# A change to a kernel

A Trainium2 kernel in raw Bass. Each change is traced through the code before it is run; then its result is given, and at the end why.

## The inputs

From the reference program:

~~~python
kernel_name = 'mk_conv_seq_d1_conv_nhwc64_566d78'
_drawn_inputs = setup_inputs
def setup_inputs(seed: int = 0):
    np.random.seed(seed)
    _w = jnp.asarray
    def _rec_inputs():
        import jax
        import jax.numpy as jnp
        _gk = jax.random.key(seed)
        x = 7.22e-05 + 1 * jax.random.normal(jax.random.fold_in(_gk, 1), (8, 128, 128, 64), jnp.float32)
        return x
    x = _rec_inputs()
    def _L0_conv_setup():
        import jax, jax.numpy as jnp
        import numpy as np
        KR = 3
        def _neighborhood(x):
            B, H, W, C = x.shape
            xp = jnp.pad(x, ((0, 0), (1, 1), (1, 1), (0, 0)))
            views = [xp[:, 1 + i:1 + i + H, 1 + j:1 + j + W, :] for i in (-1, 0, 1) for j in (-1, 0, 1)]
            return jnp.stack(views, axis=3)
        def _conv(x, w, b):
            return jax.lax.conv_general_dilated(x, w, window_strides=(1, 1), padding='SAME', dimension_numbers=('NHWC', 'HWIO', 'NHWC')) + b
        key = jax.random.key(seed)
        ks = jax.random.split(key, 10)
        B, H, W, D = (8, 128, 128, 64)
        g = lambda k, shape, fan: jax.random.normal(k, shape, jnp.float32) * np.float32(1.0 / np.sqrt(fan))
        return {'x': jax.random.normal(ks[0], (B, H, W, D), jnp.float32), 'Q_P': g(ks[1], (D, D), D), 'K_P': g(ks[2], (D, D), D), 'V_P': g(ks[3], (D, D), D), 'ff1_kernel': g(ks[4], (3, 3, D, D), 9 * D), 'ff1_bias': jax.random.normal(ks[5], (D,), jnp.float32) * 0.01, 'ff2_kernel': g(ks[6], (3, 3, D, 2 * D), 9 * D), 'ff2_bias': jax.random.normal(ks[7], (2 * D,), jnp.float32) * 0.01, 'ff3_kernel': g(ks[8], (3, 3, 2 * D, D), 9 * 2 * D), 'ff3_bias': jax.random.normal(ks[9], (D,), jnp.float32) * 0.01}
    _L0_conv_all = _L0_conv_setup()
    _L0_conv_in = {k: v for k, v in _L0_conv_all.items() if k in ('Q_P', 'K_P', 'V_P', 'ff1_kernel', 'ff1_bias', 'ff2_kernel', 'ff2_bias', 'ff3_kernel', 'ff3_bias', )}
    del _L0_conv_all
    return {
        "x": x,
        "L0_conv_Q_P": _L0_conv_in["Q_P"],
        "L0_conv_K_P": _L0_conv_in["K_P"],
        "L0_conv_V_P": _L0_conv_in["V_P"],
        "L0_conv_ff1_kernel": _L0_conv_in["ff1_kernel"],
        "L0_conv_ff1_bias": _L0_conv_in["ff1_bias"],
        "L0_conv_ff2_kernel": _L0_conv_in["ff2_kernel"],
        "L0_conv_ff2_bias": _L0_conv_in["ff2_bias"],
        "L0_conv_ff3_kernel": _L0_conv_in["ff3_kernel"],
        "L0_conv_ff3_bias": _L0_conv_in["ff3_bias"],
    }
def setup_inputs(seed=0):
    import zlib
    import numpy as np
    out = dict(_drawn_inputs(seed))
    spreads = {}
    factors = {'L0_conv_ff1_bias': 21.716, 'L0_conv_ff2_bias': 8.0, 'L0_conv_ff3_bias': 8.0}
    for name, (base, spread) in spreads.items():
        noise = np.random.default_rng([zlib.crc32(name.encode()), seed]).standard_normal(out[name].shape)
        drawn = base * np.exp(spread * noise) if base else spread * noise
        out[name] = jnp.asarray(drawn.astype(out[name].dtype))
    for name, factor in factors.items():
        out[name] = (out[name] * factor).astype(out[name].dtype)
    return out
~~~

## The kernel

This version passes the check below. Parts that the changes do not touch are left out, as marked.

~~~python
from contextlib import ExitStack
import concourse.bass as bass
from concourse import mybir
import numpy as np
F32 = mybir.dt.float32
F32R = mybir.dt.float32r
BF16 = mybir.dt.bfloat16
ALU = mybir.AluOpType
ACT = mybir.ActivationFunctionType
AX_X = mybir.AxisListType.X
IMAGES, H, W, C = 8, 128, 128, 64
PAIRS = IMAGES // 2
BAND = 8
BANDS = H // BAND
STEPS = BANDS + 1
ALL_STEPS = PAIRS * STEPS
PATCH = 8
HALO = PATCH + 2
KEYS = HALO * HALO
PATCHES = W // PATCH
GROUP = 4
GROUPS = PATCHES // GROUP
HALF = PATCHES // 2
WP = W + 2
WT = W // 2
RP = BAND // 2
RUN = PAIRS * BANDS
LOADS = RUN + 1
FINAL = RUN + 1
FIRST = 0
DRAIN, LAST = BANDS, BANDS + 1
NEG = -3.0e38
FULL = slice(0, 128)
LOWER, UPPER = slice(0, C), slice(C, 128)
STREAMS = (2, 1, 0, 3)
PARTS = (slice(1, 3), slice(0, 4, 3))
CONV1, CONV3, ODD, EVEN = range(4)
FILLS = 12
ACT_READS, DVE_READS, RELUS = 5, 9, 3
def fill_of(which, j):
    return j if which == CONV3 else 4 + 2 * j + (which == EVEN)
def bank_of(which, j):
    return j if which == CONV3 else 2 * j + (which == EVEN)
V, MIX, ASK = 1, 2, 3
def pairs1(k):
    return (0, 1) if k == DRAIN else (0, RP)
def pairs2(k):
    return (0, 1) if k == DRAIN else (0, RP)
def pairs3(k):
    return (0, 2) if k == LAST else (0, RP)
def pairs(which, k):
    return (pairs1, pairs3, pairs2, pairs2)[which](k)
def new_slots(which, k):
    return {CONV1: 1, ODD: 1, EVEN: 2}[which] if k == DRAIN else RP
def build(nc, x_bands, x_keys, qt2, kt, vbd, w1, w2, w3, b1, b2, b3, window, eye, eye16, out):
    with ExitStack() as ctx:
        def sb(name, shape, dt):
            return ctx.enter_context(nc.sbuf_tensor(name, shape, dt))
        def pb(name, shape):
            return ctx.enter_context(nc.psum_tensor(name, shape, F32))
        def sem(name):
            return ctx.enter_context(nc.semaphore(name))
# ... lines 63 to 65 left out
        v_sb = sb("v_sb", [128, 128], F32)
# ... lines 67 to 69 left out
        w3f = sb("w3f", [128, 4, 4, 128], F32)
        bias = sb("bias", [128, 3], F32)
        window_sb = sb("window_sb", [128, KEYS], BF16)
        eye_sb = sb("eye_sb", [128, 128], F32)
        eye16_sb = sb("eye16_sb", [128, 128], BF16)
# ... lines 75 to 101 left out
        dodd = sb("dodd", [128, RP + 2, 4, 2, WT], F32)
        deven = sb("deven", [128, RP + 1, 4, 2, WT], F32)
        xc_of, xs_of = [xc], [xs]
        for t, lo in ((deven, 1), (dodd, 2)):
            flat = t[:, lo:lo + RP].rearrange("c s m i w -> c (s m i w)")
            xc_of.append(flat[:, 0:HALO * WP].rearrange("c (r w) -> c r w", w=WP))
            xs_of.append(flat[:, HALO * WP:HALO * WP + BAND * W // 2].rearrange("c (r w) -> c r w", w=W // 2))
        d_new = {CONV1: du, ODD: dodd[:, 2:RP + 2], EVEN: deven[:, 1:RP + 1]}
        at = 0
        raws = []
        for slots in (2, 2, 4, 4):
            n = slots * 3 * 128
            raws.append(work[:, at:at + n].rearrange("c (s t n) -> c s t n", s=slots, t=3))
            at += n
        half1 = work[:, at:at + 512].rearrange("c (i s n) -> c i s n", i=2, s=2)
        half2, half3 = (work[:, at + n:at + n + 512].rearrange("c (s n) -> c s n", s=4) for n in (512, 1024))
        w2_mid = dodd[:].rearrange("c s m i w -> c (s m i w)")[:, 0:1024].rearrange("c (m s n) -> c m s n", m=2, s=4)
        conv_banks = pb("conv_banks", [128, 4, 512])
        side_banks = pb("side_banks", [128, 4, 512])
        near_banks, far_banks = side_banks[:, 0:2], side_banks[:, 2:4]
        r_banks, first_banks = conv_banks[:, 2:4], conv_banks[:, 0:2]
        score_banks = (far_banks, near_banks)
        def conv2_bank(which, j):
            return conv_banks[:, bank_of(which, j)] if j < 2 else side_banks[:, 2 * (which == EVEN) + j % 2]
        const_in = sem("const_in")
        w1_in = sem("w1_in")
        w2_in = sem("w2_in")
        w3_in = sem("w3_in")
        w1_stage = [sem(f"w1{i}_stage") for i in range(2)]
        w2_stage = sem("w2_stage")
        w3_stage = sem("w3_stage")
        w1_ready = sem("w1_ready")
        w2_ready = sem("w2_ready")
        w3_ready = sem("w3_ready")
        zeroed = sem("zeroed")
        pool_zeroed = sem("pool_zeroed")
        qk_done = sem("qk_done")
        qk_ready = sem("qk_ready")
        xc_in = sem("xc_in")
        xk_in = sem("xk_in")
        xr_in = sem("xr_in")
        early_in = [sem(f"early{b}_in") for b in (1, 2)]
        first_xk_in = sem("first_xk_in")
        qk_in = sem("qk_in")
# ... lines 146 to 163 left out
        act_read = sem("act_read")
        dve_read = sem("dve_read")
# ... lines 166 to 171 left out
        out_ready = sem("out_ready")
# ... lines 173 to 178 left out
        def schedule(eng, step):
            def pair(p, last=False):
                g0 = p * BANDS
                step(g0 + 1, p, 1, g0 + 2, 0, ASK)
                with eng.Fori(0, (BANDS - 2) // 2 - (2 if last else 0)) as h:
                    for j in range(2):
                        step(g0 + h * 2 + (2 + j), p, 2 + j, g0 + h * 2 + (3 + j), 1 - j, ASK)
# ... lines 186 to 190 left out
            for n, att in enumerate((ASK, MIX, V, 0)):
                G = RUN - 4 + n
                step(G, PAIRS - 1, 2 + n % 2, G + 1, 1 - n % 2, att)
            step(RUN, PAIRS - 1, DRAIN, RUN, 0, 0)
        def filled(G, which, j):
            return G * FILLS + (fill_of(which, j) + 1)
        def act_reads(G, which, behind=0, image=1):
            n = {CONV1: 1 + image, CONV3: 3, ODD: 4, EVEN: 5}[which]
            return G * ACT_READS + (n + ACT_READS - ACT_READS * behind - (2 if G is FINAL else 0))
        def middle_read(G, which, behind=0, image=1):
            n = {CONV1: 1 + image, CONV3: 4, ODD: 6, EVEN: 7}[which]
            return G * DVE_READS + (n + DVE_READS - DVE_READS * behind - (3 if G is FINAL else 0))
        def outer_read(G, which, behind=0):
            n = {CONV1: 3, CONV3: 5, ODD: 8, EVEN: 9}[which]
            return G * DVE_READS + (n + DVE_READS - DVE_READS * behind - (3 if G is FINAL else 0))
        def half1_done(G, k, image):
            return G * 8 + (4 if k == DRAIN else 2 * image + 2)
        def relus(G, which, behind=0):
            return G * RELUS + ({CONV1: 1, ODD: 2, EVEN: 3}[which] - RELUS * behind)
        def parts(G, part, behind=0):
            return G * 2 + (part + 1 + 2 - 2 * behind)
        def carries(k, b):
            return b * 96 - {DRAIN: 0, LAST: 96}.get(k, 48)
        def streams_of(raw, mid):
            return (0, raw[:, :, 0]), (1, mid[:, 0]), (2, mid[:, 1]), (3, raw[:, :, 2])
# ... lines 216 to 224 left out
        def split_weights(engine, wait, raw, wh, wl, mid, stage):
            wait(stage, 3)
            for m, g in streams_of(raw, mid):
                last = engine.tensor_copy(wh[:, m], g)
            last.then_inc(stage, 1)
            wait(stage, 4)
            for m, g in streams_of(raw, mid):
                last = engine.tensor_tensor(wl[:, m], g, wh[:, m].bitcast(F32), ALU.subtract)
            return last
        def whole_weights(engine, wait, raw, wf, half, stage):
            g0, g1, g2 = (raw[:, :, t] for t in range(3))
            engine.tensor_tensor(half, g0, g2, ALU.add).then_inc(stage, 1)
            wait(stage, 1)
            engine.tensor_tensor(wf[:, 1], half, g1, ALU.add)
            engine.tensor_tensor(wf[:, 2], half, g1, ALU.subtract).then_inc(stage, 1)
            wait(stage, 2)
            engine.tensor_copy(wf[:, 0], g0)
            engine.tensor_scalar(wf[:, 3], g2, -1.0, None, ALU.mult)
            return engine.tensor_scalar(wf[:, 1:3], wf[:, 1:3], 0.5, None, ALU.mult)
        @block.sync
        def _(sp):
            def load_xc(b, xc=xc, xc_in=xc_in):
                sp.dma_start(xc[:], x_bands[b]).then_inc(xc_in, 16)
            def load_xs(b, xs=xs, xs_in=xs_in):
                for rows, image in ((LOWER, UPPER), (UPPER, LOWER)):
                    sp.dma_start(xs[rows], x_bands[b][image, 1:1 + BAND, 1 + W // 2:1 + W]).then_inc(xs_in, 16)
            def load_xk(b, xk=xk, xk_in=xk_in):
                sp.dma_start(xk[:], x_keys[b]).then_inc(xk_in, 16)
            def load_xr(b):
                for i in range(2):
                    for odd, rows in ((i, LOWER), (1 - i, UPPER)):
                        sp.dma_start(xr[rows, :, i],
                                     x_bands[b][i * C:i * C + C, 1 + odd:1 + BAND:2, 1:1 + W]).then_inc(xr_in, 16)
            def keep(to, at, par, lo):
                for i, rows, image in ((0, FULL, FULL), (1, LOWER, UPPER), (1, UPPER, LOWER)):
                    sp.dma_start(kept[rows, to, at:at + 2, i],
                                 tf[image, par, lo:lo + 2, i, 1:1 + W]).then_inc(carried, 16)
            def keep_first(to, par):
                keep(to, 2, par, 0)
            def keep_last(to, par):
                keep(to, 0, par, 2)
            load_xc(0)
            load_xs(0)
            sp.dma_start(raws[0], w1).then_inc(w1_in, 16)
            for rows, other in ((LOWER, UPPER), (UPPER, LOWER)):
                sp.dma_start(raws[1][rows], w1[other]).then_inc(w1_in, 16)
            load_xk(0, first_xk, first_xk_in)
            sp.wait_ge(pool_zeroed, 1)
            load_xs(1, xs_of[1], early_in[0])
            load_xc(1, xc_of[1], early_in[0])
            load_xr(0)
            load_xs(2, xs_of[2], early_in[1])
            load_xc(2, xc_of[2], early_in[1])
            load_xk(1)
            sp.dma_start(raws[2], w2).then_inc(w2_in, 16)
            sp.dma_start(raws[3], w3).then_inc(w3_in, 16)
            sp.wait_ge(scores_done, 8)
            load_xs(3)
            load_xc(3)
            sp.wait_ge(t_ready, 1)
            load_xr(1)
            keep_first(1, 0)
            sp.wait_ge(mixed, 4)
            load_xk(2)
            slots = out.rearrange("c g s i w -> c (g s) i w")
            def store(G, p, k):
                lo, hi = pairs3(k)
                sp.wait_ge(out_ready, G + 1)
                first = (G + p) * RP
                if k == 1:
                    to = slots[:, bass.ds(first - RP, 12)].rearrange("c (n s) i w -> c n s i w", s=6)[:, :, 0:2]
                    sp.dma_start(to, sums[CONV3].rearrange("c (n s) i w -> c n s i w", n=2)).then_inc(sent, 16)
                else:
                    sp.dma_start(slots[:, bass.ds(first, hi - lo)], sums[CONV3][:, lo:hi]).then_inc(sent, 16)
            def step(G, p, k, b, par, att):
# ... lines 300 to 311 left out
                sp.wait_ge(tile_done, filled(G, CONV3, 3))
                sp.dma_start(dodd[:, 0:2], dodd[:, RP:RP + 2]).then_inc(v_kept, 16)
                sp.dma_start(deven[:, 0:1], deven[:, RP:RP + 1]).then_inc(v_kept, 16)
                if p is not None:
                    store(G, p, k)
                else:
                    sp.wait_ge(out_ready, G + 1)
                if k != DRAIN:
                    keep_last(k % 2, k % 2)
# ... lines 321 to 337 left out
        def _(pe):
            def await_r(b):
                pe.wait_ge(xc_in, b * 16 - 16)
                pe.wait_ge(xs_in, b * 32 - 32)
            def r_product(b, xc=xc, xs=xs):
                near, far = xc[:, 1:1 + BAND, 1:65], xs[:]
                for n, band, done, swap in ((0, near, r_done[0], False), (1, far, r_done[1], True)):
                    for rows in (LOWER, UPPER):
                        to = (UPPER if rows is LOWER else LOWER) if swap else rows
                        bank = r_banks[to, n].rearrange("c (a r s) -> c a r s", r=PATCH, s=PATCH)
                        nc.tensor.matmul(bank, qk[rows],
                                         band[rows].rearrange("c r (a s) -> c a r s", s=PATCH),
                                         start=True, stop=True).then_inc(done, 1)
            banks = [[both[:, n, 0:GROUP * KEYS].rearrange("q (a n) -> q a n", n=KEYS) for n in range(2)]
                     for both in score_banks]
            def masks(half):
                mask = window_sb[:].rearrange("q (o n) -> q o n", o=1).broadcast_to([128, GROUP, KEYS])
                for n, swap in ((0, False), (1, True)):
                    for rows in (LOWER, UPPER):
                        to = (UPPER if rows is LOWER else LOWER) if swap else rows
                        nc.tensor.matmul(banks[half][n][to], eye16_sb[rows, rows], mask[rows], start=True, stop=False)
            def scores(b, half, xc=xc):
                for a in range(GROUP):
                    for n, swap in ((0, False), (1, True)):
                        patch = half * HALF + n * GROUP + a
                        for rows in (LOWER, UPPER):
                            to = (UPPER if rows is LOWER else LOWER) if swap else rows
                            mm = nc.tensor.matmul(banks[half][n][to, a], rq[rows, patch],
                                                  xc[rows, :, patch * PATCH:patch * PATCH + HALO],
                                                  start=False, stop=a == GROUP - 1)
                            if a == GROUP - 1:
                                mm.then_inc(scores_done, 1)
            def turn(b, half):
                for a in range(HALF):
                    for n, rows in enumerate((LOWER, UPPER)):
                        last = nc.tensor.transpose(score_banks[half][0:KEYS, n, a * C:(a + 1) * C],
                                                   prob[rows, 2 * half + a // GROUP, a % GROUP], eye_sb[rows, rows])
                        if a == HALF - 1:
                            last.then_inc(turned, 1)
            def mix(b, half, banks=far_banks, xk=xk):
                if half == 0 and b is not FIRST:
                    pe.wait_ge(xk_in, b * 16)
                pe.wait_ge(probt_ready, b * 2 + (half + 1))
                for a in range(HALF):
                    patch = half * HALF + a
                    for i, image in enumerate((LOWER, UPPER)):
                        last = nc.tensor.matmul(banks[image, half, a * C:(a + 1) * C], xk[:, patch, image],
                                                probt[:, half, i if a < GROUP else 1 - i, a], start=True, stop=True)
                last.then_inc(mixed, 1)
            def v_product(b, banks=near_banks):
                moving = y[:].rearrange("c a (r s) -> c a r s", s=PATCH)
                for odd in range(2):
                    for i, image in ((1, UPPER), (0, LOWER)):
                        to = UPPER if odd != i else LOWER
                        bank = banks[to, i].rearrange("c (a r s) -> c a r s", r=RP, s=PATCH)
                        mm = nc.tensor.matmul(bank, v_sb[image, image], moving[image, :, odd::2], start=True, stop=True)
                        mm.then_inc(v_done, 1)
# ... lines 395 to 404 left out
            def wholes(k, outer, first, ahead=None):
                for i in range(2):
                    for n, m in enumerate((0, 3) if outer else (2, 1)):
                        if ahead and n == i == 1:
                            ahead()
                        for o in ((0,) if k == DRAIN else (0, 1)):
                            tap1(k, i, m, n, FULL, o, o, first and n == 0, n == 1 and (k == DRAIN or not first))
            def quarters(k, outer, first):
                for n, m in enumerate((0, 3) if outer else (2, 1)):
                    for i, rows, o in ((0, LOWER, 0), (0, UPPER, 1), (1, UPPER, 0), (1, LOWER, 1)):
                        if o == 1 or k != DRAIN:
                            tap1(k, i, m, n, rows, o, 1 - o, n == 0 and (first or k == DRAIN), n == 1 and not first)
            def conv3_tile(G, k, j, ahead=None):
                if j == 0:
                    pe.wait_ge(dve_read, middle_read(RUN, EVEN) if G is FINAL else middle_read(G, CONV1, image=0))
                elif j == 1 and G is not FINAL:
                    pe.wait_ge(dve_read, middle_read(G, CONV1))
                elif j == 2 and G is not FINAL:
                    pe.wait_ge(dve_read, outer_read(G, CONV1))
                lo, hi = pairs3(k)
                m, part = STREAMS[j], j // 2
# ... lines 426 to 458 left out
            def begin2(G, k, j, b, att):
                if j == 0:
                    pe.wait_ge(act_read, act_reads(G, CONV3))
                    pe.wait_ge(dve_read, middle_read(G, CONV3))
                    pe.wait_ge(du_high, G * 2 + 1)
                elif j == 1:
                    pe.wait_ge(dve_read, outer_read(G, CONV3))
                elif j == 2:
                    if att == ASK:
# ... lines 468 to 491 left out
                    odd = tap2(k, ODD, j, LOWER, 1, w, d, False, n == 2)
                    even = tap2(k, EVEN, j, UPPER, 0, w, d, False, n == 2)
                odd.then_inc(tile_done, 1)
                even.then_inc(tile_done, 1)
            pe.wait_ge(qk_in, 32)
            nc.tensor.matmul(near_banks[:, 0, 0:C], qt_sb[:], kt_sb[:], start=True, stop=True).then_inc(qk_done, 1)
            pe.wait_ge(qk_ready, 1)
            pe.wait_ge(xc_in, 16)
            pe.wait_ge(xs_in, 32)
            def masked_scores(b):
                for half in range(2):
                    masks(half)
                    scores(b, half, xc_of[b])
            def turns(b):
                for half in range(2):
                    pe.wait_ge(prob_ready, b * 2 + (half + 1))
                    turn(b, half)
            r_product(0)
            pe.wait_ge(const_in, 16 * 7)
            pe.wait_ge(r_ready, 2)
            masked_scores(0)
            pe.wait_ge(early_in[0], 48)
            r_product(1, xc_of[1], xs_of[1])
            turns(0)
            pe.wait_ge(first_xk_in, 16)
            mix(FIRST, 0, first_banks, first_xk)
            mix(FIRST, 1, first_banks, first_xk)
            pe.wait_ge(probt_ready, 2)
            pe.wait_ge(r_ready, 4)
            masked_scores(1)
            pe.wait_ge(y_ready, 2)
            v_product(0, first_banks)
            pe.wait_ge(early_in[1], 48)
            r_product(2, xc_of[2], xs_of[2])
            turns(1)
            pe.wait_ge(probt_ready, 4)
            pe.wait_ge(r_ready, 6)
            masked_scores(2)
            pe.wait_ge(t_ready, 1)
            mix(1, 0, first_banks)
            mix(1, 1, first_banks)
            pe.wait_ge(w1_ready, 1)
            pe.wait_ge(dt_done, 2)
            pe.wait_ge(y_ready, 4)
            await_r(3)
            def await_next(G, b, att):
                if G is not RUN:
                    pe.wait_ge(dve_read, middle_read(G, EVEN))
                    if att:
                        pe.wait_ge(dt_done, b * 2 + 2)
                    else:
                        pe.wait_ge(t_kept, G * 16 + 32)
                    if att == ASK:
                        await_r(b + 3)
            def await_v(G, b, att):
                if att:
                    pe.wait_ge(dve_read, outer_read(G, EVEN, 1))
                    pe.wait_ge(y_ready, b * 2 + 2)
                if att == ASK:
                    pe.wait_ge(r_ready, b * 2 + 6)
            def await_turn(b, half):
                if half == 0:
                    pe.wait_ge(y_ready, b * 2 + 4)
                pe.wait_ge(prob_ready, b * 2 + (half + 5))
            def values_and_scores(b, att):
                if att:
                    v_product(b)
                if att == ASK:
                    masks(0)
                    scores(b + 2, 0)
                    pe.wait_ge(t_ready, b + 1)
                    pe.sem_inc(phase_begun)
                    masks(1)
                    scores(b + 2, 1)
            def first_step(b):
                G, k = FIRST, 0
                r_product(b + 2)
                wholes(k, False, True)
                quarters(k, False, False)
                pe.wait_ge(r_ready, b * 2 + 6)
                wholes(k, True, True)
                quarters(k, True, False)
                pe.wait_ge(w2_ready, 1)
                for _ in range(4):
                    pe.sem_inc(tile_done)
                turns(2)
                pe.wait_ge(probt_ready, 6)
                values_and_scores(b, ASK)
                for j in range(2):
                    begin2(G, k, j, b, ASK)
                    go_on2(G, k, j)
                for j in range(2):
                    end2(G, k, j)
                pe.wait_ge(exp_done, b * GROUPS + (2 * GROUPS + 2))
                mix(b + 1, 0)
                mix(b + 1, 1)
                pe.wait_ge(y_ready, b * 2 + 4)
                turns(b + 2)
                for j in (2, 3):
                    begin2(G, k, j, b, ASK)
                    go_on2(G, k, j)
                pe.wait_ge(w3_ready, 1)
                end2(G, k, 2)
                end2(G, k, 3, lambda: await_next(G, b, ASK))
            def step(G, k, b, att):
# ... lines 597 to 604 left out
                else:
                    quarters(k, False, True)
                    if att:
                        pe.wait_ge(dve_read, outer_read(G, ODD, 1))
                        pe.wait_ge(y_ready, b * 2 + 2)
                        pe.sem_inc(phase_begun)
                        v_product(b)
                    if att == ASK:
                        pe.wait_ge(dve_read, outer_read(G, EVEN, 1))
                        pe.wait_ge(r_ready, b * 2 + 5)
                        pe.sem_inc(phase_begun)
# ... lines 616 to 652 left out
            def pair(g0, last=False):
                step(g0 + 1, 1, g0 + 2, ASK)
                with pe.Fori(0, BANDS - 2 - (3 if last else 0)) as h:
                    step(g0 + h + 2, 2, g0 + h + 3, ASK)
# ... lines 657 to 667 left out
        def _(act):
            def exps(b, g):
                act.wait_ge(max_done, b * 2 + (g // 2 + 1))
                for a in range(GROUP):
                    last = nc.scalar.activation(prob[:, g, a], score_banks[g // 2][:, g % 2, a * KEYS:(a + 1) * KEYS],
                                                ACT.Exp, bias=negmax[:, g, a:a + 1],
                                                accum_out=expsum[:, g, a:a + 1])
                last.then_inc(exp_done, 1)
            def keep_y(b, half, banks=far_banks):
                act.wait_ge(mixed, b * 2 + (half + 1))
                nc.scalar.copy(y[:, half * HALF:half * HALF + HALF],
                               banks[:, half].rearrange("c (a n) -> c a n", n=C)).then_inc(y_ready, 1)
            def keep_r(b, half):
                act.wait_ge(r_done[half], b * 2 + 2)
                nc.scalar.copy(rq[:, half * HALF:half * HALF + HALF],
                               r_banks[:, half].rearrange("c (a n) -> c a n", n=C)).then_inc(r_ready, 1)
            def keep_turned(b, half):
                act.wait_ge(turned, b * 4 + (2 * half + 2))
                nc.scalar.copy(probt[:, half],
                               score_banks[half][0:KEYS].rearrange("n i (a q) -> n i a q", q=C)).then_inc(probt_ready, 1)
            def keep_u2(G, k, i):
                lo, hi = pairs1(k)
                act.wait_ge(conv1_done, half1_done(G, k, i))
                if i == 0:
                    act.wait_ge(dve_read, middle_read(G, ODD, 1))
                nc.scalar.copy(m2_sb[:, 0, lo:hi, i],
                               conv_banks[:, i, lo * 64:hi * 64].rearrange("c (s w) -> c s w",
                                                                           w=WT)).then_inc(act_read, 1)
            def keep_m2(G, k, which):
                lo, hi = pairs(which, k)
                act.wait_ge(tile_done, filled(G, which, 0))
                if which == CONV3:
                    act.wait_ge(dve_read, middle_read(RUN, EVEN) if G is FINAL else middle_read(G, EVEN, 1))
                else:
                    act.wait_ge(dve_read, middle_read(G, CONV1 if which == ODD else CONV3))
                bank = (conv_banks[:, 0] if which == CONV3 else conv2_bank(which, 0)).rearrange("c (s i w) -> c s i w",
                                                                                                i=2, w=WT)
                nc.scalar.copy(m2_sb[:, which % 2, lo:hi], bank[:, lo:hi]).then_inc(act_read, 1)
            def relu_conv1(G, k):
                act.wait_ge(dve_read, outer_read(G, CONV1))
                act.wait_ge(d_done[CONV1], parts(G, 1, 1))
                lo, hi = pairs1(k)
                to = relued[CONV1]
                rows = LOWER if k == DRAIN else FULL
                if k == DRAIN:
                    nc.scalar.copy(to[UPPER, 0, :, 1:1 + W], zeros[UPPER, 0])
                nc.scalar.activation(
                    to[rows, lo:hi, :, 1:1 + W].rearrange("c s i (w n) -> c n s i w", n=2),
                    sums1[rows, :, lo:hi], ACT.Relu, bias=bias[rows, 0:1]).then_inc(relu_done, 1)
            def relu_conv2(G, k, which, behind=0):
                act.wait_ge(dve_read, outer_read(G, which, behind))
                act.wait_ge(d_done[which], parts(G, 1, 1 + behind))
                lo, hi = pairs2(k)
                to = relued[which]
                if k == DRAIN and which == EVEN:
                    nc.scalar.copy(to[:, 1, :, 1:1 + W], zeros[:, 0])
                nc.scalar.activation(to[:, lo:hi, :, 1:1 + W], sums[which][:, lo:hi], ACT.Relu,
                                     bias=bias[:, 1:2]).then_inc(relu_done, 1)
            def u_high(G, k, part):
                act.wait_ge(d_done[CONV1], parts(G, part))
                if part == 0:
                    act.wait_ge(u_kept, G * 32 + 32)
                streams, n = PARTS[part], new_slots(CONV1, k)
                nc.scalar.copy(duh[:, 1:n + 1, streams], du[:, 0:n, streams]).then_inc(du_high, 1)
            for dst, src in ((qt_sb, qt2), (kt_sb, kt)):
                act.dma_start(dst[:], src).then_inc(qk_in, 16)
            for dst, src in ((window_sb, window), (eye16_sb, eye16), (eye_sb, eye), (v_sb, vbd)):
                act.dma_start(dst[:], src).then_inc(const_in, 16)
            for i, src in enumerate((b1, b2, b3)):
                act.dma_start(bias[:, i:i + 1], src).then_inc(const_in, 16)
            act.wait_ge(zeroed, 1)
            nc.scalar.copy(expinv[:, 0], expsum[:, 0])
            def halves(keep, b, *banks):
                for half in range(2):
                    keep(b, half, *banks)
            def attend(b):
                for g in range(GROUPS):
                    exps(b, g)
            halves(keep_r, 0)
            attend(0)
            halves(keep_r, 1)
            halves(keep_turned, 0)
            halves(keep_y, 0, first_banks)
            attend(1)
            halves(keep_r, 2)
            halves(keep_turned, 1)
            exps(2, 0)
            exps(2, 1)
            halves(keep_y, 1, first_banks)
            halves(keep_r, 3)
            exps(2, 2)
            exps(2, 3)
            act.wait_ge(pool_zeroed, 1)
            act.wait_ge(const_in, 16 * 7)
            def first_step(G, k, b):
                keep_u2(G, k, 0)
                keep_u2(G, k, 1)
                halves(keep_turned, b + 1)
                relu_conv1(G, k)
                keep_m2(G, k, CONV3)
                u_high(G, k, 0)
                attend(b + 2)
                halves(keep_y, b + 1)
                u_high(G, k, 1)
                halves(keep_turned, b + 2)
                keep_m2(G, k, ODD)
                keep_m2(G, k, EVEN)
            def step(G, p, k, b, par, att):
                if p is None:
                    return first_step(G, k, b)
                if att == ASK:
                    keep_r(b + 2, 0)
                    keep_r(b + 2, 1)
                relu_conv2(G, None, ODD, 1)
                relu_conv2(G, None, EVEN, 1)
                keep_u2(G, k, 0)
                keep_u2(G, k, 1)
                if att == ASK:
# ... lines 786 to 810 left out
        def _(dve):
            def max_scores(b, half):
                dve.wait_ge(scores_done, b * 8 + (4 * half + 4))
                nc.vector.tensor_reduce(negmax[:, 2 * half:2 * half + 2],
                                        score_banks[half][:, :, 0:GROUP * KEYS].rearrange("q g (a n) -> q g a n", n=KEYS),
                                        AX_X, ALU.max, negate=True).then_inc(max_done, 1)
            def scale(b, half):
                groups = slice(2 * half, 2 * half + 2)
                dve.wait_ge(exp_done, b * GROUPS + (2 * half + 2))
                nc.vector.reciprocal(expinv[:, groups], expsum[:, groups]).then_inc(inv_done, 1)
                dve.wait_ge(inv_done, b * 2 + (half + 1))
                p = prob[:, groups].rearrange("q g a n -> q (g a) n")
                inv = expinv[:, groups].rearrange("q g (a o) -> q (g a) o", o=1).broadcast_to([128, HALF, KEYS])
                nc.vector.tensor_tensor(p, p, inv, ALU.mult).then_inc(prob_ready, 1)
            def add_x(k, b, par, banks=near_banks):
                dve.wait_ge(v_done, b * 4 + 4)
                dve.wait_ge(xr_in, b * 64 + 64)
                if k is not None:
                    dve.wait_ge(carried, carries(k, b))
                for i in (1, 0):
                    o = tf[:, par, :, i, 1:1 + W].rearrange("c r (a s) -> c r a s", s=PATCH)
                    v = banks[:, i].rearrange("c (a r s) -> c r a s", r=RP, s=PATCH)
                    x = xr[:, :, i].rearrange("c r (a s) -> c r a s", s=PATCH)
                    last = nc.vector.tensor_tensor(o, v, x, ALU.add)
                last.then_inc(t_ready, 1)
            def finish(G, k, b):
                lo, hi = pairs3(k)
                dve.wait_ge(dve_read, outer_read(G, CONV3))
                dve.wait_ge(carried, carries(k, b))
                o = sums[CONV3][:, lo:hi]
                nc.vector.scalar_tensor_tensor(o, o, 0.0, kept[:, k % 2, lo:hi], ALU.max,
                                               ALU.add).then_inc(out_ready, 1)
            def transform(to, src, slots, part, done):
                if part == 0:
                    x1, x2 = (src[:, 0:slots, :, c:c + W - 1:2] for c in (1, 2))
                    nc.vector.tensor_tensor(to[:, 0:slots, 2], x2, x1, ALU.subtract)
                    nc.vector.tensor_tensor(to[:, 0:slots, 1], x1, x2, ALU.add).then_inc(done, 1)
                else:
                    x0, x2 = (src[:, 0:slots, :, c:c + W].rearrange("c s i (w m) -> c m s i w", m=2) for c in (0, 2))
                    outer = to[:, 0:slots, 0:4:3].rearrange("c s m i w -> c m s i w")
                    nc.vector.tensor_tensor(outer, x0, x2, ALU.subtract).then_inc(done, 1)
            def t_inputs(G, b, par, part):
                if part == 0:
                    dve.wait_ge(t_ready, b + 1)
                    if G is not None:
                        dve.wait_ge(t_kept, G * 16 + 32)
                    else:
                        dve.wait_ge(pool_zeroed, 1)
                transform(dt[:, 1:RP + 1], tf[:, par], RP, part, dt_done)
            def u_low(G, k, part):
                dve.wait_ge(du_high, G * 2 + (part + 1))
                streams, n = PARTS[part], new_slots(CONV1, k)
                nc.vector.tensor_tensor(dul[:, 1:n + 1, streams], du[:, 0:n, streams],
                                        duh[:, 1:n + 1, streams].bitcast(F32), ALU.subtract).then_inc(du_low, 1)
            def middle(G, k, which):
                lo, hi = pairs(which, k)
                bank = (conv_banks[:, 1] if which == CONV3 else conv2_bank(which, 1)).rearrange("c (s i w) -> c s i w",
                                                                                                i=2, w=WT)
                m1, m2 = bank[:, lo:hi], m2_sb[:, which % 2, lo:hi]
                left, right = (sums[which][:, lo:hi, :, n::2] for n in range(2))
                dve.wait_ge(act_read, act_reads(G, which))
                dve.wait_ge(tile_done, filled(G, which, 1))
                if which == CONV3:
                    dve.wait_ge(sent, G * 16 + 16)
                if which == CONV3:
                    nc.vector.scalar_tensor_tensor(left, m1, bias[:, 2:3], m2, ALU.add, ALU.add)
                    nc.vector.scalar_tensor_tensor(right, m1, bias[:, 2:3], m2, ALU.add,
                                                   ALU.subtract).then_inc(dve_read, 1)
                else:
                    nc.vector.tensor_tensor(left, m1, m2, ALU.add)
                    nc.vector.tensor_tensor(right, m1, m2, ALU.subtract).then_inc(dve_read, 1)
            def middle1(G, k, i):
                lo, hi = pairs1(k)
                m1 = conv_banks[:, i, 256 + lo * 64:256 + hi * 64].rearrange("c (s w) -> c s w", w=WT)
                m2 = m2_sb[:, 0, lo:hi, i]
                dve.wait_ge(act_read, act_reads(G, CONV1, image=i))
                dve.wait_ge(conv1_done, half1_done(G, k, i))
                nc.vector.tensor_tensor(sums1[:, 0, lo:hi, i], m1, m2, ALU.add)
                nc.vector.tensor_tensor(sums1[:, 1, lo:hi, i], m1, m2, ALU.subtract).then_inc(dve_read, 1)
            def outer1(G, k):
                dve.wait_ge(conv1_done, G * 8 + 8)
                dve.wait_ge(dve_read, middle_read(G, CONV1))
                if k != DRAIN:
                    m03 = conv_banks[:, 2:4].rearrange("c i (s w) -> c s i w", w=WT)
                    both = sums1.rearrange("c n s i w -> c (n s) i w")
                    nc.vector.tensor_tensor(both, m03, both, ALU.add).then_inc(dve_read, 1)
                else:
                    lo, hi = pairs1(k)
                    for n in range(2):
                        m = conv_banks[:, 2:4, n * 256 + lo * 64:n * 256 + hi * 64]
                        last = nc.vector.tensor_tensor(sums1[:, n, lo:hi], m.rearrange("c i (s w) -> c s i w", w=WT),
                                                       sums1[:, n, lo:hi], ALU.add)
                    last.then_inc(dve_read, 1)
            def outer3(G, k):
                lo, hi = pairs3(k)
                dve.wait_ge(tile_done, filled(G, CONV3, 3))
                dve.wait_ge(dve_read, middle_read(G, CONV3))
                for n in range(2):
                    m = conv_banks[:, bank_of(CONV3, 2 + n)].rearrange("c (s i w) -> c s i w", i=2, w=WT)[:, lo:hi]
                    o = sums[CONV3][:, lo:hi, :, n::2]
                    last = nc.vector.tensor_tensor(o, m, o, ALU.add)
                last.then_inc(dve_read, 1)
            def outer(G, k, which, behind=0):
                lo, hi = pairs(which, k)
                m03 = side_banks[:, 2 * (which == EVEN):2 * (which == EVEN) + 2, lo * 128:hi * 128]
                both = sums[which][:, lo:hi].rearrange("c s i (w n) -> c n (s i w)", n=2)
                dve.wait_ge(tile_done, filled(G, which, 3) if not behind else G * FILLS + (fill_of(which, 3) + 1 - FILLS))
                dve.wait_ge(dve_read, middle_read(G, which, behind))
                nc.vector.tensor_tensor(both, m03, both, ALU.add).then_inc(dve_read, 1)
            def inputs(G, k, which, part, behind=0):
                if part == 0:
                    dve.wait_ge(relu_done, relus(G, which, behind))
                    if which != CONV1:
                        dve.wait_ge(v_kept, G * 32 + (32 - 32 * behind))
                transform(d_new[which], relued[which], new_slots(which, k), part, d_done[which])
            for c in (0, WP - 1):
                for t in relued.values():
                    nc.vector.memset(t[:, :, :, c:c + 1], 0.0)
                for i in range(2):
                    nc.vector.memset(tf[:, i, :, :, c:c + 1], 0.0)
            nc.vector.memset(expsum[:], 0.0).then_inc(zeroed, 1)
            dve.wait_ge(qk_done, 1)
            nc.vector.tensor_copy(qk[:], near_banks[:, 0, 0:C]).then_inc(qk_ready, 1)
            def maxima(b):
                max_scores(b, 0)
                max_scores(b, 1)
            def scalings(b):
                scale(b, 0)
                scale(b, 1)
            maxima(0)
            dve.wait_ge(w1_in, 48)
            whole_weights(nc.vector, dve.wait_ge, raws[0], w1f[0], half1[:, 0], w1_stage[0])
            scalings(0)
            whole_weights(nc.vector, dve.wait_ge, raws[1], w1f[1], half1[:, 1], w1_stage[1]).then_inc(w1_ready, 1)
            maxima(1)
            dve.wait_ge(pool_zeroed, 1)
            add_x(None, 0, 0, first_banks)
            for part in range(2):
                t_inputs(None, 0, 0, part)
            scalings(1)
            dve.wait_ge(w2_in, 16)
            combine_weights(nc.vector, dve.wait_ge, raws[2], w2_mid, half2, w2_stage)
            maxima(2)
            split_weights(nc.vector, dve.wait_ge, raws[2], w2h, w2l, w2_mid, w2_stage).then_inc(w2_ready, 1)
            scalings(2)
            def first_step(G, k, b, par):
                middle1(G, k, 0)
                middle1(G, k, 1)
                outer1(G, k)
                dve.wait_ge(w3_ready, 1)
                inputs(G, k, CONV1, 0)
                add_x(k, b, par)
                maxima(b + 2)
                inputs(G, k, CONV1, 1)
                middle(G, k, CONV3)
                outer3(G, k)
                u_low(G, k, 0)
                finish(G, k, b)
                scalings(b + 2)
                t_inputs(G, b, par, 0)
                t_inputs(G, b, par, 1)
                u_low(G, k, 1)
                middle(G, k, ODD)
                middle(G, k, EVEN)
            def step(G, p, k, b, par, att):
                if p is None:
                    return first_step(G, k, b, par)
                outer(G, None, ODD, 1)
                outer(G, None, EVEN, 1)
                if att == ASK:
                    add_x(k, b, par)
                    inputs(G, None, ODD, 0, 1)
                    inputs(G, None, ODD, 1, 1)
                    inputs(G, None, EVEN, 0, 1)
                    middle1(G, k, 0)
                    middle1(G, k, 1)
                    max_scores(b + 2, 0)
                else:
                    inputs(G, None, ODD, 0, 1)
                    inputs(G, None, EVEN, 0, 1)
                    middle1(G, k, 0)
                    middle1(G, k, 1)
                    if att:
                        add_x(k, b, par)
                    inputs(G, None, ODD, 1, 1)
                outer1(G, k)
                if att == ASK:
                    max_scores(b + 2, 1)
                inputs(G, None, EVEN, 1, 1)
                inputs(G, k, CONV1, 0)
                inputs(G, k, CONV1, 1)
                middle(G, k, CONV3)
                if att == ASK:
                    scale(b + 2, 0)
                u_low(G, k, 0)
                if att == ASK:
                    scale(b + 2, 1)
                outer3(G, k)
                u_low(G, k, 1)
                finish(G, k, b)
                if att:
                    t_inputs(G, b, par, 0)
                    t_inputs(G, b, par, 1)
                middle(G, k, ODD)
                middle(G, k, EVEN)
                if k == DRAIN:
                    for which in (ODD, EVEN):
                        outer(G, k, which)
                    for which in (ODD, EVEN):
                        for part in range(2):
                            inputs(G, k, which, part)
            schedule(dve, step)
            middle(FINAL, LAST, CONV3)
            outer3(FINAL, LAST)
            finish(FINAL, LAST, FINAL)
        @block.gpsimd
        def _(pool):
            nc.gpsimd.memset(zeros[:], 0.0)
            nc.gpsimd.memset(zeros16[:], 0.0)
            nc.gpsimd.memset(kept[:, 0], 0.0)
            nc.gpsimd.memset(kept[:, 1, 0:2], 0.0)
            for t in (dt[:, 0:1], duh[:, 0:1].bitcast(F32), dul[:, 0:1].bitcast(F32)):
                nc.gpsimd.memset(t, 0.0)
            for t in (dodd, deven):
                nc.gpsimd.memset(t[:], 0.0)
            for i, (credit, n) in enumerate((
                    (act_read, ACT_READS), (dve_read, DVE_READS), (d_done[CONV1], 2), (d_done[ODD], 2),
                    (d_done[EVEN], 2), (sent, 32), (t_kept, 16), (u_kept, 32), (pool_zeroed, 1))):
                nc.gpsimd.memset(credits[:, i:i + 1], 0.0).then_inc(credit, n)
            pool.wait_ge(w3_in, 16)
            whole_weights(nc.gpsimd, pool.wait_ge, raws[3], w3f, half3, w3_stage).then_inc(w3_ready, 1)
def kernel(**inputs):
    import concourse.bacc as bacc
    from concourse.bass_utils import run_bass_kernel_spmd
    given = {n.removeprefix("L0_conv_"): np.asarray(a) for n, a in inputs.items()}
    f32 = np.float32
    padded = np.zeros((PAIRS, 2, H + 2, WP, C), f32)
    padded[:, :, 1:-1, 1:-1] = given["x"].reshape(2, PAIRS, H, W, C).swapaxes(0, 1)
    x_bands = np.zeros((LOADS, 128, HALO, WP), f32)
    x_keys = np.zeros((LOADS, HALO, HALO, PATCHES, 2, C), f32)
    for n in range(PAIRS * BANDS):
        p, row = n // BANDS, n % BANDS * BAND
        band = padded[p, :, row:row + HALO]
        x_bands[n] = band.transpose(0, 3, 1, 2).reshape(128, HALO, WP)
        for a in range(PATCHES):
            x_keys[n, :, :, a] = band[:, :, a * PATCH:a * PATCH + HALO].transpose(1, 2, 0, 3)
    vbd = np.zeros((128, 128), f32)
    vbd[:C, :C] = vbd[C:, C:] = given["V_P"]
    k1, k2, k3 = (given[f"ff{i}_kernel"] for i in (1, 2, 3))
    w1 = np.zeros((128, 2, 3, 128), f32)
    w2 = np.zeros((128, 4, 3, 128), f32)
    w3 = np.zeros((128, 4, 3, 128), f32)
    for c in range(3):
# ... lines 1064 to 1079 left out
    window = np.full((2, PATCH, PATCH, HALO, HALO), NEG, f32)
# ... lines 1081 to 1102 left out
    for name, a in data.items():
        arrays[name] = np.ascontiguousarray(a)
        args.append(nc.dram_tensor(name, a.shape, mybir.dt.from_np(a.dtype), kind="ExternalInput").ap())
    out = nc.dram_tensor("out", (128, ALL_STEPS + 1, RP, 2, W), F32, kind="ExternalOutput").ap()
# ... lines 1107 to 1111 left out
~~~

## The check

Each version is built for the chip and then run in the instruction-level simulator with its race detector on. The run must end, and the outputs must be finite and agree with the reference within bounds. A version can fail by a data race, a semaphore race, a deadlock, NaN or inf, wrong values, a read of memory that it has not written, or a refusal by the build. The simulator fills memory that was never written with NaN and refuses most reads of bytes that still belong to an earlier tile.

## Change 1, to the kernel above

~~~diff
--- before.py
+++ after.py
@@ -123,6 +123,7 @@
         score_banks = (far_banks, near_banks)
         def conv2_bank(which, j):
             return conv_banks[:, bank_of(which, j)] if j < 2 else side_banks[:, 2 * (which == EVEN) + j % 2]
+        mask_in = sem("mask_in")
         const_in = sem("const_in")
         w1_in = sem("w1_in")
         w2_in = sem("w2_in")
@@ -265,18 +266,17 @@
                 keep(to, 0, par, 2)
             load_xc(0)
             load_xs(0)
+            load_xc(1, xc_of[1], early_in[0])
+            load_xs(1, xs_of[1], early_in[0])
             sp.dma_start(raws[0], w1).then_inc(w1_in, 16)
             for rows, other in ((LOWER, UPPER), (UPPER, LOWER)):
                 sp.dma_start(raws[1][rows], w1[other]).then_inc(w1_in, 16)
             load_xk(0, first_xk, first_xk_in)
-            sp.wait_ge(pool_zeroed, 1)
-            load_xs(1, xs_of[1], early_in[0])
-            load_xc(1, xc_of[1], early_in[0])
+            load_xc(2, xc_of[2], early_in[1])
+            load_xs(2, xs_of[2], early_in[1])
             load_xr(0)
-            load_xs(2, xs_of[2], early_in[1])
-            load_xc(2, xc_of[2], early_in[1])
+            sp.dma_start(raws[2], w2).then_inc(w2_in, 16)
             load_xk(1)
-            sp.dma_start(raws[2], w2).then_inc(w2_in, 16)
             sp.dma_start(raws[3], w3).then_inc(w3_in, 16)
             sp.wait_ge(scores_done, 8)
             load_xs(3)
@@ -507,11 +507,12 @@
                     pe.wait_ge(prob_ready, b * 2 + (half + 1))
                     turn(b, half)
             r_product(0)
-            pe.wait_ge(const_in, 16 * 7)
+            pe.wait_ge(mask_in, 32)
             pe.wait_ge(r_ready, 2)
             masked_scores(0)
             pe.wait_ge(early_in[0], 48)
             r_product(1, xc_of[1], xs_of[1])
+            pe.wait_ge(const_in, 16 * 5)
             turns(0)
             pe.wait_ge(first_xk_in, 16)
             mix(FIRST, 0, first_banks, first_xk)
@@ -530,10 +531,11 @@
             pe.wait_ge(t_ready, 1)
             mix(1, 0, first_banks)
             mix(1, 1, first_banks)
+            await_r(3)
+            r_product(3)
             pe.wait_ge(w1_ready, 1)
             pe.wait_ge(dt_done, 2)
             pe.wait_ge(y_ready, 4)
-            await_r(3)
             def await_next(G, b, att):
                 if G is not RUN:
                     pe.wait_ge(dve_read, middle_read(G, EVEN))
@@ -565,7 +567,6 @@
                     scores(b + 2, 1)
             def first_step(b):
                 G, k = FIRST, 0
-                r_product(b + 2)
                 wholes(k, False, True)
                 quarters(k, False, False)
                 pe.wait_ge(r_ready, b * 2 + 6)
@@ -731,7 +732,9 @@
                 nc.scalar.copy(duh[:, 1:n + 1, streams], du[:, 0:n, streams]).then_inc(du_high, 1)
             for dst, src in ((qt_sb, qt2), (kt_sb, kt)):
                 act.dma_start(dst[:], src).then_inc(qk_in, 16)
-            for dst, src in ((window_sb, window), (eye16_sb, eye16), (eye_sb, eye), (v_sb, vbd)):
+            for dst, src in ((window_sb, window), (eye16_sb, eye16)):
+                act.dma_start(dst[:], src).then_inc(mask_in, 16)
+            for dst, src in ((eye_sb, eye), (v_sb, vbd)):
                 act.dma_start(dst[:], src).then_inc(const_in, 16)
             for i, src in enumerate((b1, b2, b3)):
                 act.dma_start(bias[:, i:i + 1], src).then_inc(const_in, 16)
@@ -758,13 +761,13 @@
             exps(2, 2)
             exps(2, 3)
             act.wait_ge(pool_zeroed, 1)
-            act.wait_ge(const_in, 16 * 7)
+            act.wait_ge(const_in, 16 * 5)
             def first_step(G, k, b):
                 keep_u2(G, k, 0)
                 keep_u2(G, k, 1)
                 halves(keep_turned, b + 1)
                 relu_conv1(G, k)
-                keep_m2(G, k, CONV3)
+                act.sem_inc(act_read)
                 u_high(G, k, 0)
                 attend(b + 2)
                 halves(keep_y, b + 1)
@@ -953,22 +956,23 @@
             maxima(2)
             split_weights(nc.vector, dve.wait_ge, raws[2], w2h, w2l, w2_mid, w2_stage).then_inc(w2_ready, 1)
             scalings(2)
+            dve.wait_ge(w3_in, 16)
+            whole_weights(nc.vector, dve.wait_ge, raws[3], w3f, half3, w3_stage).then_inc(w3_ready, 1)
             def first_step(G, k, b, par):
                 middle1(G, k, 0)
                 middle1(G, k, 1)
                 outer1(G, k)
-                dve.wait_ge(w3_ready, 1)
+                for _ in range(2):
+                    dve.sem_inc(dve_read)
+                dve.sem_inc(out_ready)
                 inputs(G, k, CONV1, 0)
                 add_x(k, b, par)
+                u_low(G, k, 0)
                 maxima(b + 2)
                 inputs(G, k, CONV1, 1)
-                middle(G, k, CONV3)
-                outer3(G, k)
-                u_low(G, k, 0)
-                finish(G, k, b)
-                scalings(b + 2)
                 t_inputs(G, b, par, 0)
                 t_inputs(G, b, par, 1)
+                scalings(b + 2)
                 u_low(G, k, 1)
                 middle(G, k, ODD)
                 middle(G, k, EVEN)
@@ -986,10 +990,14 @@
                     middle1(G, k, 1)
                     max_scores(b + 2, 0)
                 else:
+                    if k == DRAIN:
+                        middle1(G, k, 0)
+                        middle1(G, k, 1)
                     inputs(G, None, ODD, 0, 1)
                     inputs(G, None, EVEN, 0, 1)
-                    middle1(G, k, 0)
-                    middle1(G, k, 1)
+                    if k != DRAIN:
+                        middle1(G, k, 0)
+                        middle1(G, k, 1)
                     if att:
                         add_x(k, b, par)
                     inputs(G, None, ODD, 1, 1)
@@ -1031,14 +1039,10 @@
             nc.gpsimd.memset(kept[:, 1, 0:2], 0.0)
             for t in (dt[:, 0:1], duh[:, 0:1].bitcast(F32), dul[:, 0:1].bitcast(F32)):
                 nc.gpsimd.memset(t, 0.0)
-            for t in (dodd, deven):
-                nc.gpsimd.memset(t[:], 0.0)
             for i, (credit, n) in enumerate((
                     (act_read, ACT_READS), (dve_read, DVE_READS), (d_done[CONV1], 2), (d_done[ODD], 2),
                     (d_done[EVEN], 2), (sent, 32), (t_kept, 16), (u_kept, 32), (pool_zeroed, 1))):
                 nc.gpsimd.memset(credits[:, i:i + 1], 0.0).then_inc(credit, n)
-            pool.wait_ge(w3_in, 16)
-            whole_weights(nc.gpsimd, pool.wait_ge, raws[3], w3f, half3, w3_stage).then_inc(w3_ready, 1)
 def kernel(**inputs):
     import concourse.bacc as bacc
     from concourse.bass_utils import run_bass_kernel_spmd
~~~

### Trace

1. Diff in order.
 - New semaphore `mask_in`.
 - SP: early loads of bands 1 and 2 (into `deven`, `dodd`) lose `pool_zeroed`, and w2 is loaded before `load_xk(1)`.
 - PE: `mask_in` 32, then `const_in` 80 before `turns(0)`.
 - PE: `await_r(3)` and `r_product(3)` move ahead of `w1_ready`, the latter out of `first_step`.
 - ACT: constants split over two semaphores; `keep_m2(CONV3)` in the first step becomes `act.sem_inc(act_read)`.
 - DVE: w3 preparation moves here from Pool; CONV3 `middle`, `outer3`, `finish` become two `dve_read` and one `out_ready` increments; `u_low` and `scalings` move.
 - DVE: at DRAIN, `middle1` moves up.
 - Pool: the memsets of `dodd` and `deven` go, and the w3 work goes.

2. Constants. `window` and `eye16` give `mask_in` 32. `eye`, `v` and three biases give `const_in` 5*16 = 80. Masks use `eye16_sb` and `window_sb` after 32; `turn` uses `eye_sb` after 80. ACT waits 80 before using biases. Closed by these counts.

3. `r_product(3)`. `await_r(3)` needs `xc_in` 32 and `xs_in` 64, which are bands 0 and 3. SP sends band 3 after `scores_done` 8, so nothing circular arises. It writes `conv_banks[:, 2:4]`; their last reader is `keep_r(2)`, and PE has waited `r_ready` 6 before `masked_scores(2)`. `mix(1, ...)` uses `conv_banks[:, 0:2]`. Closed by that wait.

4. w3 on DVE. `raws[3]` arrives with `w3_in` 16; `half3` and `half2` are disjoint by `at + 512` and `at + 1024`. Stage waits are 1 and 2, as inside `whole_weights`. The operands are SBUF fp32 and legal on VectorE. PE still waits `w3_ready`, and DVE's later first-step work follows in its queue. Before `inputs(G, k, CONV1, 0)` writes `du`, `outer1` waits for `dve_read` 11, which `middle1` gives behind the w3 work; with that wait, closed for data order as far as printed.

5. First-step counters, G=0. `act_read`: credit 5, `keep_u2` to 6 and 7, `sem_inc` to 8, ODD to 9, EVEN to 10. `act_reads(0, ODD)` = 4+5 = 9. `dve_read`: credit 9, `middle1` to 10 and 11, `outer1` to 12, two increments to 14, ODD 15, EVEN 16. `middle_read(0, ODD)` = 15. The totals agree, so no missing count makes a hang.

6. Can the bare increments overtake? `outer1` ends with a completion increment to 12; directly after it stand two `dve.sem_inc(dve_read)`, with no wait between. `relu_conv1` waits `outer_read(0, CONV1)` = 12 and reads `sums1`. The Trainium skill, on PSUM, says a sequencer-only increment waits for dispatch, not for completion. If `sem_inc` is of that class, 11+1 meets the wait while `outer1` still writes `sums1`. Whether the builder lowers it so is not printed. The fault is possible, not certain. ACT's own increment follows `relu_conv1`; reaching the awaited `dve_read` value already requires DVE to have waited on `act_read` 7, so that one closes.

7. `dodd` and `deven` without a memset: who writes these bytes? `dodd` is [128, 6, 4, 2, 64], 512 floats a slot. `w2_mid` takes flat 0:1024, slots 0 and 1. The early band 2 uses slots 2 to 5, 2048 floats: `HALO * WP` = 1300 plus `BAND * W // 2` = 512, together 1812. The last 236 floats, slot 5 offsets 276 to 511, have no printed writer before the `inputs` of G=1 in the new version. `deven` slots 1 to 4 likewise leave 236 floats at the end of slot 4.

8. Are those tails read before a write? At G=0 SP runs, after `tile_done` 4,
 `sp.dma_start(dodd[:, 0:2], dodd[:, RP:RP + 2])` and `sp.dma_start(deven[:, 0:1], deven[:, RP:RP + 1])`.
 `RP` is 4, so the sources are `dodd` slots 4 and 5 and `deven` slot 4, tails included. PE supplies 4 by its increments after `w2_ready`.
 Does a hidden line skip G=0? At G=1 `inputs(..., ODD, 0, 1)` waits `v_kept` at 1*32+32-32 = 32, no credit for `v_kept` is in Pool's list, and these two copies give exactly 32. So they run for G=0.
 Could DVE have transformed into the slots first? The first ODD and EVEN `inputs` come at G=1 behind that same wait, so no. The read precedes any write of the tails on every schedule. Formerly `nc.gpsimd.memset(t[:], 0.0)` covered them.

9. Where the unwritten values go. They land in `dodd` slot 1 and `deven` slot 0, streams 2 and 3. Conv3 at G=1 takes the kept slots for its first pairs; tap lines are left out. The k==1 store sends two pairs to output slots 0 and 1 for p=0, which look like rows before the first image. The final answer may therefore stay clean, but the read of unwritten bytes itself has happened.

10. Remaining places. `kept[:, 0]` memset against `keep_last(0, 0)`: SP waited `t_ready` 1, and `add_x` follows DVE's `pool_zeroed` wait, so it closes. `u_low(G, k, 0)` needs `du_high` 1, issued by ACT before `attend`, so moving it before `maxima` makes no cycle. `scalings` after `t_inputs`: `t_kept` 32 comes from SP lines left out. DRAIN `middle1`: ACT's `keep_u2` does not wait on that step's `inputs`, so it closes.

11. Weighing. The certain fault is the G=0 DMA reading the `dodd` and `deven` tails, whose only writer ahead of it was removed. The early `dve_read` increments are a possible semaphore race and rank behind it. Forecast: failure by a read of memory never written.

Verdict before the run: it reads memory that it has not written, or goes out of bounds (chance of passing: 34 in 100).

### Result

The version failed with a semaphore race.

~~~text
SemaphoreRace: Activation (I-5758) waits for semaphore $143 dve_read >= 12, which can be met by DVE (I-6924) (incremented it to 10), DVE (I-6928) (incremented it to 11), DVE (I-6931) (incremented it to 12) and also by DVE (I-6924) (incremented it to 10), DVE (I-6928) (incremented it to 11), DVE (I-6932) (incremented it to 13): on hardware the wait may pass after either.
~~~

## Trying a fix

Step 6 found this fault: I-6931 is `outer1`, whose completion gives 12, and I-6932 is the first bare `dve.sem_inc(dve_read)`, listed at 13. ACT's wait for 12 in `relu_conv1` can count the latter instead; DVE must first await 12.

~~~diff
--- before.py
+++ after.py
@@ -963,4 +963,5 @@
                 middle1(G, k, 1)
                 outer1(G, k)
+                dve.wait_ge(dve_read, outer_read(G, CONV1))
                 for _ in range(2):
                     dve.sem_inc(dve_read)
~~~

`outer_read(0, CONV1)` is 12, reached by `outer1` alone, so both bare increments follow those that ACT counts. The totals stay 14, 15 and 16 and no cycle arises, since `outer1` needs nothing later. The main risk is a hidden second fault: the unwritten tails of `dodd` and `deven` are copied at G=0, though their values probably end in discarded rows. The early `out_ready` increment also rests on left-out waits of SP. Chance of passing: 62 in 100.

The patched version read memory that it had not written, or went out of bounds.

~~~text
RuntimeError: Attempt to read data for sbuf tensor dodd (id: 44) accessed memory that's partially uninitialized
~~~

### A second try, on top of the first

The first cure held as far as this run shows: the race is gone, and the fault that it hid appears, the one found in steps 7 and 8. The message names `dodd`. At G=0 SP copies `dodd[:, RP:RP + 2]`, slots 4 and 5. The early band fills `HALO * WP` + `BAND * W // 2` = 1812 of the 2048 floats of slots 2 to 5, so the last 236 have no writer before that copy. The change removed the memset that had written them. The following copy of `deven` slot 4 has the same gap. A repair must write both tails without touching bytes that SP now loads early. Pool can do so before its `pool_zeroed` increment, which DVE awaits before `w2_ready`, PE's `tile_done` increments and these copies; restored full memsets would race with the loads.

~~~diff
--- before.py
+++ after.py
@@ -1041,4 +1041,7 @@
             for t in (dt[:, 0:1], duh[:, 0:1].bitcast(F32), dul[:, 0:1].bitcast(F32)):
                 nc.gpsimd.memset(t, 0.0)
+            for t, lo in ((deven, 1), (dodd, 2)):
+                flat = t[:, lo:lo + RP].rearrange("c s m i w -> c (s m i w)")
+                nc.gpsimd.memset(flat[:, HALO * WP + BAND * W // 2:RP * 4 * 2 * WT], 0.0)
             for i, (credit, n) in enumerate((
                     (act_read, ACT_READS), (dve_read, DVE_READS), (d_done[CONV1], 2), (d_done[ODD], 2),
~~~

Both copies then read only written bytes: loaded band data and zeros in floats 1812 to 2047. The memsets are disjoint from the early loads and ordered before the copies through `pool_zeroed`, DVE, PE and `tile_done`. Slots 0 and 1 of `dodd` rest on `w2_mid`, likely written whole by left-out lines. The remaining risk is a third fault in waits that are not printed, such as those around `carried` and the early `out_ready`. Chance of passing: 76 in 100.

The patched version passed the check.

The pass confirms that both faults are gone for the check. The added wait orders the bare increments after completion of `outer1`, so by the code it cures the race on a chip as well (not run). The tail memsets remove the unwritten read; no run shows that those bytes would have changed an output that is used, and the rest of the copied slots holds band data in the passing version as well. The `deven` memset was not tested apart from the `dodd` one, since the message names only `dodd`. No overlap on DVE is given up: the next `inputs(G, k, CONV1, 0)` already waits for `relu_done`, which follows ACT's wait for 12. Pool keeps two short memsets. That `w2_mid` is written whole rests on left-out lines.

## Why change 1 failed

The deciding rule is in the Trainium skill's page on PSUM: semaphore operations run on the sequencer, which waits only for the dispatch of earlier instructions. Before the change there was no bare increment here: the next one of `dve_read` came from `middle(G, k, CONV3)`, which waits for `act_read` 8, given by `keep_m2` after `relu_conv1` on ACT's queue. A chip could be harmed too (not run): ACT may read `sums1` while `outer1` is still writing it.

The second fault follows the check's own rule: the simulator refuses most reads of bytes that nothing has written, and a `dma_start` source counts among them, whatever later becomes of the copy. Before the change, Pool's full memsets wrote these bytes, and SP's wait for `pool_zeroed` kept the early loads behind them.

The trace in hindsight. Step 6 found the real pair and the exact arithmetic, 11+1 meeting 12, then left it as "possible, not certain" because "Whether the builder lowers it so is not printed". The PSUM page names semaphore operations among the sequencer-only instructions, so the missing wait between `outer1` and `sem_inc` sufficed for the forecast. Step 11 ranked it second, although it is what the first run reported.

The 236-float tails of steps 7 and 8 were counted correctly, 4*512 - 1812. The first run stopped at the race before it could show them; the first try's run then reported the unwritten read in `dodd`. So the verdict named a real fault, but not the one met first. The patched version, which zeroes the tails in `deven` and `dodd`, passed. Step 9's guess that the tails end in discarded rows was not tested by any run.

To carry over. When work that increments a semaphore on completion is replaced by bare `sem_inc` calls, check that each bare increment is ordered either after the earlier increments, for instance by a wait of the engine for its own previous one, or after every wait that counts them; with neither order, a wait on the earlier value can be met by the wrong one. When a memset is removed because loads now fill the buffer, count whether they fill every byte that is read later, by a copy or by anything else.
